# A change to a kernel

A Trainium2 kernel in raw Bass. Each change is traced through the code before it is run; then its result is given, and at the end why.

## The inputs

From the reference program:

~~~python
kernel_name = 'mk_prb_d4_jaxref_r8_4963f0'
~~~

The reference program's inputs, by name, type and shape:

~~~text
L0_attn_hidden_states: float32 [2, 2048, 128]
L0_attn_in_proj_w: float32 [128, 512]
L0_attn_conv_w: float32 [256, 4]
L0_attn_conv_b: float32 [256]
L0_attn_x_proj_w: float32 [256, 96]
L0_attn_dt_proj_w: float32 [64, 256]
L0_attn_dt_proj_b: float32 [256]
L0_attn_dt_ln_w: float32 [64]
L0_attn_b_ln_w: float32 [16]
L0_attn_c_ln_w: float32 [16]
L0_attn_A_log: float32 [256, 16]
L0_attn_D_skip: float32 [256]
L0_attn_out_proj_w: float32 [256, 128]
L0_attn_input_ln_w: float32 [128]
L0_attn_pre_moe_ln_w: float32 [128]
L0_attn_gate_w: float32 [128, 512]
L0_attn_up_w: float32 [128, 512]
L0_attn_down_w: float32 [512, 128]
L0_ffn_gate_w: float32 [32, 128]
L0_ffn_expert_gate: float32 [32, 64, 128]
L0_ffn_expert_up: float32 [32, 64, 128]
L0_ffn_expert_down: float32 [32, 128, 64]
L0_ffn_shared_gate_w: float32 [64, 128]
L0_ffn_shared_up_w: float32 [64, 128]
L0_ffn_shared_down_w: float32 [128, 64]
L1_attn_attention_mask: int32 [4, 512]
L1_attn_Wk: float32 [128, 128]
L1_attn_bk: float32 [128]
L1_attn_Wka: float32 [128, 128]
L1_attn_bka: float32 [128]
L1_attn_Wv: float32 [128, 128]
L1_attn_bv: float32 [128]
L1_attn_gamma: float32 [128]
L1_attn_beta: float32 [128]
L1_ffn_router_w: float32 [128, 4]
L1_ffn_router_b: float32 [4]
L1_ffn_load_balancer: float32 [4]
L1_ffn_sw_w1: float32 [128, 512]
L1_ffn_sw_w3: float32 [128, 512]
L1_ffn_sw_w2: float32 [512, 128]
L1_ffn_me_eq_w: float32 [128, 128]
L1_ffn_me_eq_b: float32 [128]
L1_ffn_me_wv: float32 [128, 128]
L1_ffn_me_bv: float32 [128]
L1_ffn_me_wo: float32 [128, 128]
L1_ffn_me_bo: float32 [128]
L1_ffn_me_c1w: float32 [128, 256]
L1_ffn_me_c1b: float32 [256]
L1_ffn_me_c2w: float32 [256, 128]
L1_ffn_me_c2b: float32 [128]
L1_ffn_ce_syn_w: float32 [128, 128]
L1_ffn_ce_syn_b: float32 [128]
L1_ffn_ce_wv: float32 [128, 128]
L1_ffn_ce_bv: float32 [128]
L1_ffn_ce_wo: float32 [128, 128]
L1_ffn_ce_bo: float32 [128]
L1_ffn_ce_n1g: float32 [128]
L1_ffn_ce_n1b: float32 [128]
L1_ffn_ce_f1w: float32 [128, 256]
L1_ffn_ce_f1b: float32 [256]
L1_ffn_ce_f2w: float32 [256, 128]
L1_ffn_ce_f2b: float32 [128]
L1_ffn_ce_n2g: float32 [128]
L1_ffn_ce_n2b: float32 [128]
L1_ffn_ce_gen_w: float32 [128, 128]
L1_ffn_ce_gen_b: float32 [128]
L1_ffn_ml_w1: float32 [128, 512]
L1_ffn_ml_b1: float32 [512]
L1_ffn_ml_w2: float32 [512, 128]
L1_ffn_ml_b2: float32 [128]
L2_attn_qkv_w: float32 [384, 128]
L2_attn_proj_w: float32 [128, 128]
L2_attn_proj_b: float32 [128]
L2_attn_curvature: float32 [1, 4, 1, 1]
L2_ffn_weight: float32 [128, 128]
L3_attn_Wq: float32 [128, 128]
L3_attn_bq: float32 [128]
L3_attn_Wk: float32 [128, 128]
L3_attn_bk: float32 [128]
L3_attn_Wv: float32 [128, 128]
L3_attn_bv: float32 [128]
L3_attn_Wo: float32 [128, 128]
L3_attn_bo: float32 [128]
L3_ffn_Wq: float32 [128, 512]
L3_ffn_Wkv: float32 [128, 1024]
L3_ffn_Ws: float32 [128, 8]
L3_ffn_Wo: float32 [8, 64, 128]
L3_ffn_bo: float32 [8, 128]
~~~

## The kernel

This version passes the check below. Parts that the changes do not touch are left out, as marked.

~~~python
from contextlib import ExitStack, contextmanager
import numpy as np
import concourse.bass as bass
from concourse import mybir
F32 = mybir.dt.float32
BF16 = mybir.dt.bfloat16
ALU = mybir.AluOpType
ACT = mybir.ActivationFunctionType
AX = mybir.AxisListType
B, S, D = 2, 2048, 128
T = B * S
CH = 512
NC = T // CH
CPB = S // CH
# ... lines 15 to 19 left out
        self.at, n = {}, 0
# ... lines 21 to 56 left out
class Scope:
# ... lines 58 to 70 left out
    def sb(self, name, shape, dt=F32):
        return self.stack.enter_context(self.nc.sbuf_tensor(f"{self.name}_{name}", shape, dt))
    def ps(self, name, shape, dt=F32):
        return self.stack.enter_context(self.nc.psum_tensor(f"{self.name}_{name}", shape, dt))
    def sem(self, name):
        self.sems.append(self.nc.alloc_semaphore(f"{self.name}_{name}"))
        return self.sems[-1]
def wait(eng, sem, value, alone=None):
    eng.wait_ge(sem, value)
    if alone is not None:
        eng.sem_inc(alone, 1)
class Steps:
    def __init__(self, eng, sem):
        self.eng, self.sem, self.base, self.k = eng, sem, 0, 0
# ... lines 85 to 90 left out
        base = self.base + self.k
# ... lines 92 to 95 left out
        self.base, self.k = base + n * per, 0
def load(nc, name, pairs):
    with Scope(nc, name) as sc:
        loaded = sc.sem("loaded")
        with nc.Block() as block:
            @block.sync
            def _(sp):
                for dst, src in pairs:
                    sp.dma_start(dst, src).then_inc(loaded, 16)
                sp.wait_ge(loaded, 16 * len(pairs))
# ... lines 106 to 111 left out
        ps = sc.ps("ps", [128, NC * CH])
# ... lines 113 to 115 left out
        act_waits, dve_waits = sc.sem("act_waits"), sc.sem("dve_waits")
# ... lines 117 to 119 left out
            def _(pe):
                if center:
                    with pe.Fori(0, NC) as c:
                        pe.matmul(cols(ps[0:mean_w.shape[1], :], c), mean_w, cols(src, c), start=True, stop=True).then_inc(mean_ready, 1)
                with pe.Fori(0, NC) as c:
                    wait(pe, squared, c + 1)
                    pe.matmul(cols(ps[0:mean_w.shape[1], :], c), mean_w, cols(sq, c), start=True, stop=True).then_inc(var_ready, 1)
# ... lines 127 to 157 left out
        ps = sc.ps("ps", [128, NC * CH])
        ready, act_done, dve_done = sc.sem("ready"), sc.sem("act_done"), sc.sem("dve_done")
        counts = {"act": 0, "dve": 0}
        before = []
# ... lines 162 to 167 left out
        def place(job, b, k):
            pad = job.get("pad", 0)
            return job["dst"][:, bass.ds(b * (S + pad) + k * CH + pad, CH)]
# ... lines 171 to 213 left out
def expert_blocks(nc, name, src, blocks, weights, dst, resid, bias=None):
# ... lines 215 to 219 left out
        w_ps, o_ps = sc.ps("w_ps", [128, 2, CH]), sc.ps("o_ps", [128, CH])
        g_sb, h_sb = sc.sb("g_sb", [128, 2, CH]), sc.sb("h_sb", [128, 2, CH])
        gate_ready, factors_ready = sc.sem("gate_ready"), sc.sem("factors_ready")
        act_done, hid_done, own = sc.sem("act_done"), sc.sem("hid_done"), sc.sem("dve_step")
        down_done, out_free, pe_waits = sc.sem("down_done"), sc.sem("out_free"), sc.sem("pe_waits")
# ... lines 225 to 278 left out
    pad, RING = K_CONV - 1, 8
    with Scope(nc, "inconv") as sc:
        ps = sc.ps("ps", [128, RING, CH])
        made, copied, conv_step, conv_done, silu_done = (sc.sem(n) for n in ("made", "copied", "conv_step", "conv_done", "silu_done"))
        def place(c, shift):
            return slice((c // CPB) * (S + pad) + (c % CPB) * CH + shift, (c // CPB) * (S + pad) + (c % CPB) * CH + shift + CH)
# ... lines 285 to 331 left out
        own, added = sc.sem("dve_step"), sc.sem("added")
# ... lines 333 to 435 left out
        g_ps, u_ps, w_ps, o_ps = (sc.ps(n, [128, CH]) for n in ("g_ps", "u_ps", "w_ps", "o_ps"))
# ... lines 437 to 442 left out
        pool_waits, dve_waits, act_waits = (sc.sem(n) for n in ("pool_waits", "dve_waits", "act_waits"))
# ... lines 444 to 523 left out
                def emit(g):
                    for n in range(NE):
                        decays(g, n)
                        if known(g, n, 1):
                            sigmoid(*at(g, n, 1))
# ... lines 529 to 536 left out
                def weigh(g, n):
                    lasting(c_copied, blk(g, n) + 2)
                    for k in range(2):
                        lasting(scanned, u(g, n, k) + 3)
                        lasting(hc_used, u(g, n, k) + 1)
                        pool.tensor_tensor(hC[:, k, :], h[:, k, :], c_sb[:, :], ALU.mult).then_inc(hc_ready, 1)
# ... lines 543 to 545 left out
                def emit(g):
                    for n in range(NE):
                        weigh(g, n)
                        if known(g, n, 1):
                            silu(*at(g, n, 1))
# ... lines 551 to 574 left out
                def keep(g, n, k):
                    wait(dve, scanned, u(g, n, k) + 3)
                    dve.tensor_copy(carry[:, n + k * D_STATE:n + k * D_STATE + 1], h[:, k, CH - 1:CH]).then_inc(carried, 1)
# ... lines 578 to 640 left out
def build(nc, io):
    Scope.ended = []
    with ExitStack() as top:
        def keep(name, shape, dt=F32):
            return top.enter_context(nc.sbuf_tensor(name, shape, dt))
# ... lines 646 to 693 left out
        mm = pe.matmul(ps[:, t * n:(t + 1) * n], src[:, t * 128:(t + 1) * 128], w, start=True, stop=True)
    return mm
def top_mask(dve, steps, score, sel, k, e, tri, gt, eq, rank):
    other = score.unsqueeze(2).to_broadcast([128, NT, e, e])
# ... lines 698 to 709 left out
        ps = sc.ps("ps", [128, T], BF16)
        own, parts_done, turned, copied = sc.sem("dve_step"), sc.sem("parts_done"), sc.sem("turned"), sc.sem("copied")
# ... lines 712 to 726 left out
            def _(pe):
                pe.wait_ge(parts_done, 1)
                for q in range(NT // per):
                    for t in range(q * per, (q + 1) * per):
                        mm = pe.transpose(ps[0:3 * e, t * 128:(t + 1) * 128], parts[:, t, :], ident_b)
                    mm.then_inc(turned, 1)
# ... lines 733 to 735 left out
        score, work = sc.sb("score", [128, NT, NE0]), sc.sb("work", [128, NT, NE0])
# ... lines 737 to 739 left out
        ps = sc.ps("ps", [128, NT * NE0])
        own, logits_ready, scored = sc.sem("dve_step"), sc.sem("logits_ready"), sc.sem("scored")
        maxed = sc.sem("maxed")
        with nc.Block() as block:
            @block.tensor
            def _(pe):
                router_logits(pe, ps, src, router, NE0).then_inc(logits_ready, 1)
            @block.scalar
            def _(act):
                act.wait_ge(logits_ready, 1)
                act.activation(score[:, :, :].rearrange("p t e -> p (t e)"), ps[:, :], ACT.Sigmoid).then_inc(scored, 1)
# ... lines 751 to 775 left out
        at = p.at["router"][0]
# ... lines 777 to 783 left out
        own, weighted, act_steps = sc.sem("dve_step"), sc.sem("weighted"), sc.sem("act_step")
# ... lines 785 to 816 left out
        top, total = sc.sb("top", [128, NT, 1]), sc.sb("total", [128, NT, 1])
        ps, b_ps = sc.ps("ps", [128, NT * NE1]), sc.ps("b_ps", [128, len(biases), NE1])
        b_sb = sc.sb("b_sb", [128, len(biases), NE1])
        biases_ready = sc.sem("biases_ready")
        own, logits_ready, shifted, exped = sc.sem("dve_step"), sc.sem("logits_ready"), sc.sem("shifted"), sc.sem("exped")
        with nc.Block() as block:
            @block.tensor
            def _(pe):
                for k, b in enumerate(biases):
                    mm = pe.matmul(b_ps[:, k, :], ones_row, b, start=True, stop=True)
                mm.then_inc(biases_ready, 1)
                router_logits(pe, ps, src, router, NE1).then_inc(logits_ready, 1)
            @block.scalar
            def _(act):
                act.wait_ge(shifted, 1)
                act.activation(ex[:, :, :], rank[:, :, :], ACT.Exp).then_inc(exped, 1)
# ... lines 833 to 854 left out
        w_ps, o_ps = sc.ps("w_ps", [128, 2, n, CH]), sc.ps("o_ps", [128, 2, CH])
        o_sb = sc.sb("o_sb", [128, 2, CH])
        spread, out_ready, out_copied = sc.sem("spread"), sc.sem("out_ready"), sc.sem("out_copied")
        own, done = sc.sem("dve_step"), sc.sem("done")
# ... lines 859 to 870 left out
            def _(act):
                for c in range(NC):
                    act.wait_ge(out_ready, c + 1)
                    if c >= 2:
                        act.wait_ge(done, c - 1)
                    act.activation(o_sb[:, c % 2, :], o_ps[:, c % 2, :], ACT.Identity, bias=bias).then_inc(out_copied, 1)
# ... lines 877 to 899 left out
        ps = sc.ps("ps", [128, 8, CH])
# ... lines 901 to 945 left out
HEADS, HD = 16, 8
N_DOT, N_HYP = 6, 4
ST = S // 128
# ... lines 949 to 952 left out
        ps = sc.ps("ps", [128, NT * n])
        made, copied = sc.sem("made"), sc.sem("copied")
        with nc.Block() as block:
            @block.tensor
            def _(pe):
                for t in range(NT):
                    mm = pe.matmul(ps[:, t * n:(t + 1) * n], src[:, t * 128:(t + 1) * 128], w, start=True, stop=True)
                    if t % per == per - 1:
                        mm.then_inc(made, 1)
            @block.scalar
            def _(act):
                for q in range(NT // per):
                    act.wait_ge(made, q + 1)
                    act.activation(dst[:, q * per:(q + 1) * per, :],
                                   ps[:, q * CH:(q + 1) * CH].rearrange("p (t n) -> p t n", n=n), ACT.Copy).then_inc(copied, 1)
# ... lines 968 to 977 left out
        turned, sq = sc.sb("turned", [128, 2, CH]), sc.sb("sq", [128, 2, CH])
# ... lines 979 to 990 left out
                def project(n):
                    j, c = steps_of[n]
                    if n >= 2:
                        pe.wait_ge(rotated, n - 1)
                    pe.matmul(a_ps[:, n % 2, :], jobs[j]["w"], cols(xn, c), start=True, stop=True)
                    pe.matmul(t_ps[:, n % 2, :], jobs[j]["ws"], cols(xn, c), start=True, stop=True).then_inc(projected, 1)
# ... lines 997 to 1093 left out
        turned_sb = sc.sb("turned", [128, 3, 2, 128], BF16)
        ps = sc.ps("ps", [128, 3, 2, 128], BF16)
        own, split, turned, copied, stored = (sc.sem(k) for k in ("dve_step", "split", "turned_", "copied", "stored"))
# ... lines 1097 to 1111 left out
            def _(pe):
                pe.wait_ge(split, 1)
                for q in range(3):
                    for k, (o, w) in enumerate(pieces):
                        mm = pe.transpose(ps[0:w, q, k, :], parts[:, q, o:o + w], ident_b)
                    mm.then_inc(turned, 1)
            @block.sync
            def _(sp):
                sp.wait_ge(copied, len(pieces))
                for q in range(3):
                    for k, (o, w) in enumerate(pieces):
                        sp.dma_start(dram[q, o:o + w, :], turned_sb[0:w, q, k, :]).then_inc(stored, 16)
                sp.wait_ge(stored, 48 * len(pieces))
Q_STACK, K_STACK = (0, 0, 0, 1, 1, 2), (0, 1, 2, 0, 1, 0)
NP = len(Q_STACK)
def load_stacks(sp, q_dst, k_dst, qd, kd, head, b, sem, rows=HD, at=0):
# ... lines 1128 to 1133 left out
def causal_pass(nc, name, loads, rows, pairs, head0, values, o_dram, z_dram, mask_b, ident_b, chain=None):
    nh = 2 * len(STEPS)
    SP_RING, P_RING = 3, 4
# ... lines 1137 to 1139 left out
        P = sc.sb("P", [128, P_RING, 2, CH])
        o_sb = sc.sb("o_sb", [128, S])
        s_ps, o_ps = sc.ps("s_ps", [128, SP_RING, 2, CH]), sc.ps("o_ps", [128, CH])
        loaded, v_ready = [sc.sem(f"loaded{hp}") for hp in range(pairs)], sc.sem("v_ready")
        scored, exped, summed = sc.sem("scored"), sc.sem("exped"), sc.sem("summed")
        o_copied, o_stored, pool_step = sc.sem("o_copied"), sc.sem("o_stored"), sc.sem("pool_step")
        alone, sp_waits = sc.sem("pool_waits"), sc.sem("sp_waits")
# ... lines 1147 to 1240 left out
def paired_pass(nc, name, loads, rows, pairs, head0, values, o_dram, z_dram, mask_b, ident_b, ext):
    nh = 2 * len(STEPS)
    SP_RING, P_RING, M_RING, PER_N = 2, 4, 3, 2
# ... lines 1244 to 1252 left out
        P = sc.sb("P", [128, P_RING, 2, CH])
        o_sb = sc.sb("o_sb", [128, 2, S])
        mu = sc.sb("mu", [128, 2, ST, CPB])
        s_ps, m_ps, o_ps = sc.ps("s_ps", [128, SP_RING, 2, CH]), sc.ps("m_ps", [128, M_RING, CH]), sc.ps("o_ps", [128, CH])
        loaded, m_loaded = [sc.sem("loaded0"), sc.sem("loaded1")], [sc.sem("m_loaded0"), sc.sem("m_loaded1")]
        v_ready, filled, cleared = sc.sem("v_ready"), sc.sem("filled"), sc.sem("cleared")
        scored, exped, summed = sc.sem("scored"), sc.sem("exped"), sc.sem("summed")
        m_scored, reduced, kept = sc.sem("m_scored"), sc.sem("reduced"), sc.sem("kept")
        o_copied, o_stored = sc.sem("o_copied"), [sc.sem("o_stored0"), sc.sem("o_stored1")]
        n_dma, m_dma = [0], [0]
        def half(c, n=64):
            return slice(64 * c, 64 * c + n)
# ... lines 1265 to 1521 left out
                def shift(n):
                    qc, _, lo = STEPS[n // 2]
                    half = n % 2
                    dve.wait_ge(logged, hp * nh + (n + 1))
                    dve.tensor_tensor(u[:, n % 4, :, lo:], u[:, n % 4, :, lo:], mb[:, qc, 2 * half:2 * half + 2, lo:],
                                      ALU.subtract).then_inc(shifted, 1)
# ... lines 1528 to 1567 left out
                def score(hp, n):
                    lo = STEPS[n // 2][2]
                    at = u[:, n % 4, :, lo:]
                    act.wait_ge(scaled, hp * nh + (n + 1))
                    steps(act.activation(at, at, ACT.Ln))
                    act.activation(at, at, ACT.Exp, scale=-1.0).then_inc(logged, 1)
# ... lines 1574 to 1591 left out
NH3, DH3, TOP3 = 8, 64, 3
def column_softmax_sums(nc, qd, kd, r_dram, xn, side_weights, side_dram):
    NHD, G, RING, E_RING, LAG = B * 16, 8, 3, 12, 11
    HALF = S // 2
    rows = NP * HD
    FIRST, LOOP = 2, 6
    N_LOOP = (NHD - FIRST) // LOOP
    with Scope(nc, "cs") as sc:
        q, k = sc.sb("q", [128, 2, S], BF16), sc.sb("k", [128, 2, S], BF16)
        E = sc.sb("E", [128, E_RING, 2, HALF])
        neg, z = sc.sb("neg", [128, 2, G, 2]), sc.sb("z", [128, 2, G, 2])
# ... lines 1603 to 1606 left out
        s_ps, r_ps, side_ps = sc.ps("s_ps", [128, RING, HALF]), sc.ps("r_ps", [128, CH]), sc.ps("side_ps", [128, CH])
# ... lines 1608 to 1610 left out
        SIDE_AT = {at + n: (kind, ((0,), (1,), (2, 3))[n]) for kind, at in enumerate((3, 7, 11)) for n in range(3)}
        loaded, r_stored = [sc.sem("loaded0"), sc.sem("loaded1")], [sc.sem("r_stored0"), sc.sem("r_stored1")]
        scored, maxed, exped = sc.sem("scored"), sc.sem("maxed"), sc.sem("exped")
        gap_ready, gap_exped, w_ready = sc.sem("gap_ready"), sc.sem("gap_exped"), sc.sem("w_ready")
        summed, r_copied, own, cleared = sc.sem("summed"), sc.sem("r_copied"), sc.sem("pool_step"), sc.sem("cleared")
# ... lines 1616 to 1618 left out
        class Segment:
# ... lines 1620 to 1627 left out
            def slot(self, t, ring, per_tile=1):
# ... lines 1629 to 1633 left out
        with nc.Block() as block:
            @block.sync
            def _(sp):
                def get(it, p):
                    head = it * 2 + p
# ... lines 1639 to 1672 left out
            def _(pe):
                def score(seg, t, h):
# ... lines 1675 to 1678 left out
                    for c in range(2):
                        half = slice(64 * c, 64 * c + 64)
# ... lines 1681 to 1695 left out
                def side(seg, e, kind, quarters):
# ... lines 1697 to 1702 left out
                    for j in quarters:
                        part = slice(j * 128, (j + 1) * 128)
# ... lines 1705 to 1708 left out
                def emit(seg):
# ... lines 1710 to 1717 left out
                last = Segment(N_LOOP - 1, LOOP)
# ... lines 1719 to 1721 left out
            def _(act):
                def emit(seg):
                    for t in seg.tiles():
# ... lines 1725 to 1732 left out
                        if t % ST in SIDE_AT and SIDE_AT[t % ST][1][-1] == 3:
                            kind, e = SIDE_AT[t % ST][0], t // ST
# ... lines 1735 to 1743 left out
            def _(pool):
# ... lines 1745 to 1754 left out
                def join(seg, n):
# ... lines 1756 to 1769 left out
                def emit(seg):
# ... lines 1771 to 1780 left out
            def _(dve):
# ... lines 1782 to 1796 left out
                def emit(seg):
                    for t in seg.tiles():
                        for h in range(2):
                            u, j, g = 2 * t + h, t % G, (t // G) % 2
                            dve.wait_ge(scored, seg.count(2 * ST, u + 1))
                            dve.tensor_reduce(neg[:, g, j, h:h + 1], s_ps[:, seg.slot(u, RING, 2), :], AX.X, ALU.max,
                                              negate=True).then_inc(maxed, 1)
# ... lines 1804 to 1813 left out
                last = Segment(N_LOOP - 1, LOOP)
                invert(last, LOOP * ST // G - 1)
                collect(last, LOOP - 1)
def embed_attention(nc, x, xn, C, W, io, qf, kf, vf):
    with Scope(nc, "l3a") as sc:
        qd = nc.dram_tensor("q3_parts", (3, 128, T), BF16).ap()
        kd = nc.dram_tensor("k3_parts", (3, 128, T), BF16).ap()
        r_dram = nc.dram_tensor("r3", (NT, S), F32).ap()
# ... lines 1822 to 1833 left out
        spread = r_dram.rearrange("e (c t) -> c e t", c=16)
# ... lines 1835 to 1838 left out
def route_top3(nc, src, router, tri, s):
    with Scope(nc, "route3") as sc:
        sel, rank = sc.sb("sel", [128, NT, NH3]), sc.sb("rank", [128, NT, NH3])
        gt, eq = (sc.sb(n, [128, NT, NH3, NH3]) for n in ("gt", "eq"))
        ps = sc.ps("ps", [128, NT * NH3])
        own, logits_ready, scored = sc.sem("dve_step"), sc.sem("logits_ready"), sc.sem("scored")
        with nc.Block() as block:
            @block.tensor
            def _(pe):
                router_logits(pe, ps, src, router, NH3).then_inc(logits_ready, 1)
            @block.scalar
            def _(act):
                act.wait_ge(logits_ready, 1)
                act.activation(s.rearrange("p t e -> p (t e)"), ps[:, :], ACT.Sigmoid).then_inc(scored, 1)
            @block.vector
            def _(dve):
                steps = Steps(dve, own)
                dve.wait_ge(scored, 1)
                top_mask(dve, steps, s, sel[:, :, :], TOP3, NH3, tri, gt[:, :, :, :], eq[:, :, :, :], rank[:, :, :])
                steps(dve.tensor_tensor(s, s, sel[:, :, :], ALU.mult))
def start_output(nc, x, s, bo, ident, acc):
    with Scope(nc, "start") as sc:
        sT = sc.sb("sT", [NH3, 2, 4, 128])
        s_ps, a_ps = sc.ps("s_ps", [128, 2, CH]), sc.ps("a_ps", [128, 2, 4, 128])
        turned, turned_sb, added = sc.sem("turned"), sc.sem("turned_sb"), sc.sem("added")
        copied = [sc.sem("copied0"), sc.sem("copied1")]
        with nc.Block() as block:
            @block.tensor
            def _(pe):
                def turn(q):
                    if q >= 2:
                        pe.wait_ge(turned_sb, q - 1)
                    for t in range(4):
                        mm = pe.transpose(s_ps[0:NH3, q % 2, t * 128:(t + 1) * 128], s[:, 4 * q + t, :], ident)
                    mm.then_inc(turned, 1)
                turn(0)
                for q in range(NT // 4):
                    if q + 1 < NT // 4:
                        turn(q + 1)
                    if q >= 2:
                        pe.wait_ge(copied[q % 2], q // 2)
                    pe.wait_ge(turned_sb, q + 1)
                    for t in range(4):
                        tile = 4 * q + t
                        pe.matmul(a_ps[:, q % 2, t, :], x[:, tile * 128:(tile + 1) * 128], ident, start=True, stop=False)
                        mm = pe.matmul(a_ps[:, q % 2, t, :], sT[:, q % 2, t, :], bo, start=False, stop=True)
                    mm.then_inc(added, 1)
            @block.vector
            def _(dve):
                for q in range(NT // 4):
                    dve.wait_ge(turned, q + 1)
                    if q >= 2:
                        dve.wait_ge(added, q - 1)
                    dve.tensor_copy(sT[:, q % 2, :, :].rearrange("p t n -> p (t n)"), s_ps[0:NH3, q % 2, :]).then_inc(turned_sb, 1)
            @block.scalar
            def _(act):
                for q in range(NT // 4):
# ... lines 1896 to 1944 stand in the diff
                def get(it, p):
                    at = bass.ds(it * DH3, DH3)
                    for c in range(2):
                        for dst, src in ((q, qd), (k, kd)):
                            sp.dma_start(dst[half(c), p, :], src[at, p * S:(p + 1) * S]).then_inc(loaded[p], 16)
                    sp.dma_start(v[:, p, :, :].rearrange("p t d -> p (t d)"),
                                 vd[bass.ds(it, 1), :, p * ST * DH3:(p + 1) * ST * DH3].rearrange("h p n -> (h p) n")).then_inc(loaded[p], 16)
                get(0, 0)
                get(0, 1)
                with sp.Fori(0, NH3 - 1) as it:
                    for p in range(2):
                        wait(sp, weighed, it * N + (p + 1) * (N // 2), sp_waits)
# ... lines 1957 to 2068 stand in the diff
                        if u == 1:
                            if not (first and quad == 0):
                                wait(pool, zs_ready, it * QUADS + quad, pool_waits)
                            pool.tensor_tensor(psum[:, :, :], P[:, (g - 1) % RING, :, :], P[:, g % RING, :, :], ALU.add).then_inc(pooled, 2)
                        else:
                            wait(pool, pooled, it * N + g, pool_waits)
                            pool.tensor_tensor(psum[:, :, :], psum[:, :, :], P[:, g % RING, :, :], ALU.add).then_inc(pooled, 1)
                        if u == UNITS - 1:
                            if not (first and quad < 2):
                                pool.wait_ge(z_ready, it * QUADS + (quad - 1))
                            wait(pool, pooled, it * N + (g + 1), pool_waits)
                            pool.tensor_tensor(zs[:, quad % 2, :], psum[:, 0, :], psum[:, 1, :], ALU.add).then_inc(zs_ready, 1)
                heads(pool, emit)
# ... lines 2082 to 2152 stand in the diff
        parts = sc.sb("parts", [128, 2, 3, T], BF16)
        rest = sc.sb("rest", [128, 4, CH])
        ps = sc.ps("ps", [128, 4, CH])
        made, high, rested, mid, low = (sc.sem(n) for n in ("made", "high", "rested", "mid", "low"))
        stored = [sc.sem("stored0"), sc.sem("stored1")]
        steps = [(j, c) for j in range(len(jobs)) for c in range(NC)]
        with nc.Block() as block:
            @block.tensor
            def _(pe):
                for n, (j, c) in enumerate(steps):
                    if n >= 4:
                        pe.wait_ge(rested, n - 3)
                    pe.matmul(ps[:, n % 4, :], jobs[j][0], cols(xn, c), start=True, stop=True).then_inc(made, 1)
            @block.scalar
            def _(act):
                def middle(n):
                    j, c = steps[n]
                    act.wait_ge(rested, n + 1)
                    act.activation(parts[:, j % 2, 1, c * CH:(c + 1) * CH], rest[:, n % 4, :], ACT.Copy).then_inc(mid, 1)
                for n, (j, c) in enumerate(steps):
                    if c == 0 and j >= 2:
                        act.wait_ge(stored[j % 2], n_stores * (j // 2))
                    act.wait_ge(made, n + 1)
                    act.activation(parts[:, j % 2, 0, c * CH:(c + 1) * CH], ps[:, n % 4, :],
                                   ACT.Copy if jobs[j][2] is None else ACT.Identity, scale=jobs[j][1],
                                   **({} if jobs[j][2] is None else dict(bias=jobs[j][2]))).then_inc(high, 1)
# ... lines 2179 to 2182 left out
            def _(dve):
                def last(n):
                    j, c = steps[n]
                    dve.wait_ge(mid, n + 1)
                    at = slice(c * CH, (c + 1) * CH)
                    dve.tensor_tensor(parts[:, j % 2, 2, at], rest[:, n % 4, :], parts[:, j % 2, 1, at], ALU.subtract).then_inc(low, 1)
                for n, (j, c) in enumerate(steps):
# ... lines 2190 to 2196 left out
                    if n >= 2:
                        last(n - 2)
# ... lines 2199 to 2220 left out
            def _(sp):
                for dst, src in pairs:
                    sp.dma_start(dst, src).then_inc(stored, 16)
                sp.wait_ge(stored, 16 * len(pairs))
# ... lines 2225 to 2229 left out
            def _(dve):
                for n, other in enumerate(others):
                    if n:
                        dve.wait_ge(added, n)
                    dve.tensor_tensor(dst[:, :], dst[:, :], other, ALU.add).then_inc(added, 1)
def mamba(nc, x, xn, C, io, wT):
    pm, pf = PACKS["m"], PACKS["f"]
    with Scope(nc, "mamba") as sc:
        pad = K_CONV - 1
        xs, zs = sc.sb("xs", [128, 2, T]), sc.sb("zs", [128, 2, T])
# ... lines 2240 to 2276 left out
def layouts(i):
# ... lines 2278 to 2313 left out
    head = np.arange(128) // HD
# ... lines 2315 to 2329 left out
    l3 = dict(a3, FWq=i["L3_ffn_Wq"], FWk=i["L3_ffn_Wkv"][:, :512], FWv=i["L3_ffn_Wkv"][:, 512:], Ws=i["L3_ffn_Ws"],
              wo2=np.concatenate([wo, wo], axis=1).transpose(1, 0, 2), bo3=i["L3_ffn_bo"])
# ... lines 2332 to 2354 left out
    for row, block, columns in ones:
# ... lines 2356 to 2369 left out
~~~

## The check

Each version is built for the chip and then run in the instruction-level simulator with its race detector on. The run must end, and the outputs must be finite and agree with the reference within bounds. A version can fail by a data race, a semaphore race, a deadlock, NaN or inf, wrong values, a read of memory that it has not written, or a refusal by the build. The simulator fills memory that was never written with NaN and refuses most reads of bytes that still belong to an earlier tile.

## Change 1, to the kernel above

~~~diff
--- before.py
+++ after.py
@@ -1896,49 +1896,51 @@
                     act.wait_ge(added, q + 1)
                     act.activation(acc[:, 4 * q:4 * q + 4, :], a_ps[:, q % 2, :, :], ACT.Copy).then_inc(copied[q % 2], 1)
 def dense_attention(nc, qd, kd, vd, s, wo2, ident, acc):
-    QUADS, UNITS, AHEAD, NEXT, RING, SLOTS = 2 * CPB, 8, 12, 2, 8, 3
-    N = QUADS * UNITS
+    QUADS, UNITS, AHEAD, NEXT, RING, SLOTS = 2 * CPB, 8, 12, 2, 16, 2
+    N, PER_MAX = QUADS * UNITS, UNITS - 2
     with Scope(nc, "da") as sc:
         q, k = sc.sb("q", [128, 2, S]), sc.sb("k", [128, 2, S])
         v = sc.sb("v", [128, 2, ST, DH3])
         P = sc.sb("P", [128, RING, 2, CH])
-        mx, neg = sc.sb("mx", [128, 2, 4, 2]), sc.sb("neg", [128, 2, 4])
-        lift = sc.sb("lift", [128, 2, CH])
+        run, top = sc.sb("run", [128, 2, 2, CH]), sc.sb("top", [128, 2, CH])
+        neg = sc.sb("neg", [128, 2, 4])
         ones_f = sc.sb("ones_f", [128, 2])
         psum, zs = sc.sb("psum", [128, 2, CH]), sc.sb("zs", [128, 2, CH])
         rz, w = sc.sb("rz", [128, 4]), sc.sb("w", [128, 2, 4])
         o_sb = sc.sb("o_sb", [128, 2, CH])
-        s_ps = sc.ps("s_ps", [128, SLOTS, 2, CH])
+        s_ps, lift = sc.ps("s_ps", [128, SLOTS, 2, CH]), sc.ps("lift", [128, 2, CH])
         o_ps, x_ps = sc.ps("o_ps", [128, CH]), sc.ps("x_ps", [128, CH])
         loaded, cleared = [sc.sem("loaded0"), sc.sem("loaded1")], sc.sem("cleared")
-        neg_ready, spread, lifted = sc.sem("neg_ready"), sc.sem("spread"), sc.sem("lifted")
-        scored, taken, exped, weighed, pooled = sc.sem("scored"), sc.sem("taken"), sc.sem("exped"), sc.sem("weighed"), sc.sem("pooled")
+        scored, copied, maxed, joined = sc.sem("scored"), sc.sem("copied"), sc.sem("maxed"), sc.sem("joined")
+        turned, neg_ready, spread, shifted = sc.sem("turned"), sc.sem("neg_ready"), sc.sem("spread"), sc.sem("shifted")
+        exped, weighed, pooled = sc.sem("exped"), sc.sem("weighed"), sc.sem("pooled")
         zs_ready, z_ready, z_read = sc.sem("zs_ready"), sc.sem("z_ready"), sc.sem("z_read")
         o_copied, y_ready, y_added = sc.sem("o_copied"), sc.sem("y_ready"), sc.sem("y_added")
         own, alone, sp_waits, pool_waits = sc.sem("dve_step"), sc.sem("dve_waits"), sc.sem("sp_waits"), sc.sem("pool_waits")
+        act_waits, pe_waits = sc.sem("act_waits"), sc.sem("pe_waits")
         N_DMA = 5
         def half(c):
             return slice(64 * c, 64 * c + 64)
-        def units(last):
-            every = [[("max", g + AHEAD), ("exp", g + NEXT), ("exp", g + NEXT + 1), ("max", g + AHEAD + 1)] for g in range(0, N, 2)]
-            return [[u for u in step if u[1] < N or not last] for step in every]
-        START = [("max", g) for g in range(AHEAD)] + [("exp", g) for g in range(NEXT)]
-        PER = sum(len(step) for step in units(False))
-        def made_by(it, last, unit):
-            place = {u: n for n, u in enumerate(u for step in units(last) for u in step)}
-            if unit in place:
-                return it * PER + (len(START) + place[unit] + 1)
-            if isinstance(it, int) and it == 0:
-                return START.index(unit) + 1
-            early = sum(units(False), []).index((unit[0], unit[1] + N))
-            return it * PER + (len(START) + early - PER + 1)
+        def reach(eng, sem, value, alone=None):
+            if not isinstance(value, int) or value > 0:
+                wait(eng, sem, value, alone)
+        def unit(it, g):
+            return it * N + g
+        def place(g):
+            return g % N // (N // 2), g % N // UNITS, g % UNITS
+        def quad_of(it, g):
+            return it * QUADS + g // UNITS
+        def maxima_through(it, g):
+            return quad_of(it, g) * PER_MAX + max(g % UNITS - 1, 0)
         def heads(eng, emit):
-            emit(0, True, False)
+            emit(0, range(-AHEAD, N, 2), N * NH3)
             with eng.Fori(1, NH3 - 1) as it:
-                emit(it, False, False)
-            emit(NH3 - 1, False, True)
-        def before(it, quad):
-            return (it, quad - 1) if quad else (it - 1, QUADS - 1)
+                emit(it, range(0, N, 2), N * NH3)
+            emit(NH3 - 1, range(0, N, 2), N)
+        def scored_in(g, limit):
+            return [x for x in (g + AHEAD, g + AHEAD + 1) if x < limit]
+        def exped_in(g, limit):
+            return [x for x in (g + NEXT, g + NEXT + 1) if 0 <= x < limit]
         with nc.Block() as block:
             @block.sync
             def _(sp):
@@ -1957,112 +1959,109 @@
                         get(it + 1, p)
             @block.tensor
             def _(pe):
-                def scores(it, n, kind, g, slot):
-                    it, g = (it, g) if g < N else (it + 1, g - N)
-                    p, quad = g // (N // 2), g // UNITS
-                    if kind == "max" and g % (N // 2) == 0:
-                        pe.wait_ge(loaded[p], (it + 1) * (16 * N_DMA))
-                    if not (isinstance(n, int) and n < SLOTS):
-                        pe.wait_ge(taken, n - (SLOTS - 1))
+                def score(it, g):
+                    p, quad, u = place(g)
+                    if g % (N // 2) == 0:
+                        pe.wait_ge(loaded[p], (it + g // N + 1) * (16 * N_DMA))
+                    reach(pe, copied, unit(it, g - SLOTS + 1))
                     for c in range(2):
-                        if kind == "max":
-                            tile, part = (quad % CPB) * 4 + g % UNITS // 2, 2 * (g % 2) + c
-                            mm = pe.matmul(s_ps[:, slot, c, :], q[half(c), p, tile * 128:(tile + 1) * 128],
-                                           k[half(c), p, part * CH:(part + 1) * CH], start=True, stop=True)
-                        else:
-                            kt = 2 * (g % UNITS) + c
-                            mm = pe.matmul(s_ps[:, slot, c, :], k[half(c), p, kt * 128:(kt + 1) * 128],
-                                           q[half(c), p, (quad % CPB) * CH:(quad % CPB + 1) * CH], start=True, stop=True)
+                        kt = 2 * u + c
+                        mm = pe.matmul(s_ps[:, g % SLOTS, c, :], k[half(c), p, kt * 128:(kt + 1) * 128],
+                                       q[half(c), p, (quad % CPB) * CH:(quad % CPB + 1) * CH], start=True, stop=True)
                     mm.then_inc(scored, 1)
                 def weigh(it, g):
-                    p, quad, u = g // (N // 2), g // UNITS, g % UNITS
-                    pe.wait_ge(exped, it * N + (g + 1))
-                    if u == 0 and not (isinstance(it, int) and it * QUADS + quad == 0):
-                        pe.wait_ge(o_copied, it * QUADS + quad)
+                    p, quad, u = place(g)
+                    pe.wait_ge(exped, unit(it, g + 1))
+                    if u == 0:
+                        reach(pe, o_copied, quad_of(it, g))
                     for c in range(2):
                         mm = pe.matmul(o_ps[half(c), :], v[:, p, 2 * u + c, :], P[:, g % RING, c, :], start=(u == 0), stop=(u == UNITS - 1))
                     mm.then_inc(weighed, 1)
-                def spread_maxima(it, quad):
-                    pe.wait_ge(neg_ready, it * QUADS + (quad + 1))
-                    if not (isinstance(it, int) and it * QUADS + quad < 2):
-                        pe.wait_ge(y_added, it * QUADS + (quad - 1))
+                def turn(it, g):
+                    n = quad_of(it, g)
+                    pe.wait_ge(joined, n + 1)
+                    reach(pe, shifted, (n - 1) * UNITS)
                     for t in range(4):
-                        mm = pe.transpose(x_ps[:, t * 128:(t + 1) * 128], neg[:, quad % 2, t:t + 1].to_broadcast([128, 128]), ident)
+                        at = slice(t * 128, (t + 1) * 128)
+                        mm = pe.transpose(lift[:, g // UNITS % 2, at], top[:, g // UNITS % 2, at], ident)
+                    mm.then_inc(turned, 1)
+                def spread_maxima(it, g):
+                    pe.wait_ge(neg_ready, quad_of(it, g) + 1)
+                    for t in range(4):
+                        mm = pe.transpose(lift[:, g // UNITS % 2, t * 128:(t + 1) * 128],
+                                          neg[:, g // UNITS % 2, t:t + 1].to_broadcast([128, 128]), ident)
                     mm.then_inc(spread, 1)
-                def z_sums(it, quad, last=False):
-                    if last:
-                        pe.wait_ge(y_added, it * QUADS + quad)
-                    else:
-                        pe.wait_ge(lifted, it * QUADS + (quad + 2))
-                    pe.wait_ge(zs_ready, it * QUADS + (quad + 1))
+                def z_sums(it, g):
+                    n = quad_of(it, g)
+                    reach(pe, y_added, n)
+                    pe.wait_ge(zs_ready, n + 1)
                     for t in range(4):
-                        mm = pe.matmul(x_ps[:, 2 * t:2 * t + 2], zs[:, quad % 2, t * 128:(t + 1) * 128], ones_f[:, :], start=True, stop=True)
+                        mm = pe.matmul(x_ps[:, 2 * t:2 * t + 2], zs[:, g // UNITS % 2, t * 128:(t + 1) * 128], ones_f[:, :], start=True, stop=True)
                     mm.then_inc(z_ready, 1)
-                def project(it, quad):
-                    pe.wait_ge(z_read, it * QUADS + (quad + 1))
-                    pe.wait_ge(o_copied, it * QUADS + (quad + 1))
+                def project(it, g):
+                    n = quad_of(it, g)
+                    pe.wait_ge(z_read, n + 1)
+                    pe.wait_ge(o_copied, n + 1)
                     for t in range(4):
-                        mm = pe.matmul(x_ps[:, t * 128:(t + 1) * 128], o_sb[:, quad % 2, t * 128:(t + 1) * 128],
-                                       wo2[:, bass.ds(it * 128, 128)], start=True, stop=True)
+                        mm = pe.matmul(x_ps[:, t * 128:(t + 1) * 128], o_sb[:, g // UNITS % 2, t * 128:(t + 1) * 128],
+                                       wo2[:, bass.ds((it + g // N) * 128, 128)], start=True, stop=True)
                     mm.then_inc(y_ready, 1)
-                def emit(it, first, last):
-                    if first:
-                        pe.wait_ge(cleared, 1)
-                        for n, (kind, g) in enumerate(START):
-                            if (kind, g) == ("exp", 0):
-                                spread_maxima(it, 0)
-                            scores(it, n, kind, g, n % SLOTS)
-                    n = 0
-                    for g, step in zip(range(0, N, 2), units(last)):
-                        quad, u = g // UNITS, g % UNITS
-                        lag = not (first and quad == 0)
-                        for kind, unit in step:
-                            late = 1 if n < 2 else 0
-                            scores(it, it * PER + (len(START) + n + late), kind, unit, n % SLOTS)
-                            n += 1
-                        weigh(it, g)
-                        weigh(it, g + 1)
-                        if u == 0 and lag:
-                            z_sums(*before(it, quad))
-                        if u == 2 and lag:
-                            project(*before(it, quad))
-                        if u == 4 and not (last and quad == QUADS - 1):
-                            spread_maxima(*((it, quad + 1) if quad + 1 < QUADS else (it + 1, 0)))
-                    if last:
-                        z_sums(it, QUADS - 1, True)
-                        project(it, QUADS - 1)
+                def emit(it, steps, limit):
+                    for g in steps:
+                        u = g % UNITS
+                        first = isinstance(it, int) and it == 0
+                        if u == 4 and g >= -4 and g - 2 + AHEAD < limit:
+                            turn(it, g - 4 + UNITS)
+                        for x in scored_in(g, limit):
+                            score(it, x)
+                        if g >= 0:
+                            weigh(it, g)
+                            weigh(it, g + 1)
+                        if u == 0 and (g > 0 or not first and g == 0):
+                            z_sums(it, g - UNITS)
+                        if u == 2 and (g > 2 or not first and g == 2):
+                            project(it, g - 2 - UNITS)
+                        if u == 4 and g >= -4 and g - 2 + AHEAD < limit:
+                            spread_maxima(it, g - 4 + UNITS)
+                pe.wait_ge(cleared, 1)
                 heads(pe, emit)
+                z_sums(NH3 - 1, N - UNITS)
+                project(NH3 - 1, N - UNITS)
             @block.scalar
             def _(act):
-                def exp(it, last, g):
-                    act.wait_ge(taken, made_by(it, last, ("exp", g)))
+                def keep(it, g):
+                    if g % UNITS < 2:
+                        act.wait_ge(scored, unit(it, g + 1))
+                    else:
+                        act.wait_ge(maxed, maxima_through(it, g))
+                    reach(act, weighed, unit(it, g - RING + 1))
+                    reach(act, pooled, unit(it, g - RING + 1))
+                    act.activation(P[:, g % RING, :, :], s_ps[:, g % SLOTS, :, :], ACT.Copy).then_inc(copied, 1)
+                def exp(it, g):
+                    act.wait_ge(shifted, unit(it, g + 1))
                     act.activation(P[:, g % RING, :, :], P[:, g % RING, :, :], ACT.Exp).then_inc(exped, 1)
-                def copy_lift(it, quad):
-                    act.wait_ge(spread, it * QUADS + (quad + 1))
-                    act.activation(lift[:, quad % 2, :], x_ps[:, :], ACT.Copy).then_inc(lifted, 1)
-                def copy_o(it, quad):
-                    act.wait_ge(weighed, it * N + (quad + 1) * UNITS)
-                    if not (isinstance(it, int) and it * QUADS + quad < 2):
-                        act.wait_ge(y_ready, it * QUADS + (quad - 1))
-                    act.activation(o_sb[:, quad % 2, :], o_ps[:, :], ACT.Copy).then_inc(o_copied, 1)
-                def emit(it, first, last):
-                    if first:
-                        copy_lift(it, 0)
+                def copy_o(it, g):
+                    n = quad_of(it, g)
+                    act.wait_ge(weighed, unit(it, g + UNITS))
+                    reach(act, y_ready, n - 1)
+                    act.activation(o_sb[:, g // UNITS % 2, :], o_ps[:, :], ACT.Copy).then_inc(o_copied, 1)
+                def emit(it, steps, limit):
+                    for g in steps:
+                        first = isinstance(it, int) and it == 0
+                        for x in scored_in(g, limit):
+                            keep(it, x)
+                        if g % UNITS == 0 and (g > 0 or not first and g == 0):
+                            copy_o(it, g - UNITS)
+                        for x in exped_in(g, limit):
+                            exp(it, x)
+                heads(act, emit)
+                copy_o(NH3 - 1, N - UNITS)
+            @block.gpsimd
+            def _(pool):
+                def emit(it, steps, limit):
                     for g in range(N):
                         quad, u = g // UNITS, g % UNITS
-                        exp(it, last, g)
-                        if u == 1 and not (first and quad == 0):
-                            copy_o(*before(it, quad))
-                        if u == 7 and not (last and quad == QUADS - 1):
-                            copy_lift(*((it, quad + 1) if quad + 1 < QUADS else (it + 1, 0)))
-                    if last:
-                        copy_o(it, QUADS - 1)
-                heads(act, emit)
-            @block.gpsimd
-            def _(pool):
-                def emit(it, first, last):
-                    for g in range(N):
-                        quad, u = g // UNITS, g % UNITS
+                        first = isinstance(it, int) and it == 0
                         if u == 0:
                             continue
                         pool.wait_ge(exped, it * N + (g + 1))
@@ -2082,71 +2081,78 @@
             @block.vector
             def _(dve):
                 dve.memset(ones_f[:, :], 1.0).then_inc(cleared, 1)
-                steps = Steps(dve, own)
-                PER_QUAD = 1
-                def maxima(it, g, made, slot):
-                    dve.wait_ge(scored, made)
-                    dve.tensor_reduce(mx[:, g // UNITS % 2, g % UNITS // 2, g % 2:g % 2 + 1], s_ps[:, slot, :, :].rearrange("p c n -> p (c n)"),
-                                      AX.X, ALU.max, negate=True).then_inc(taken, 1)
-                def join(it, quad, made):
-                    wait(dve, taken, made, alone)
-                    if not (isinstance(it, int) and it * QUADS + quad < 2):
-                        dve.wait_ge(spread, it * QUADS + (quad - 1))
-                    dve.tensor_reduce(neg[:, quad % 2, :], mx[:, quad % 2, :, :], AX.X, ALU.min).then_inc(neg_ready, 1)
-                def shift(it, g, made, slot):
-                    quad = g // UNITS
-                    dve.wait_ge(scored, made)
+                steps_done = Steps(dve, own)
+                def maxima(it, g):
+                    u = g % UNITS
+                    if u < 2:
+                        return
+                    dve.wait_ge(scored, unit(it, g + 1))
+                    if u < 4:
+                        wait(dve, copied, unit(it, g - 1))
+                        other = P[:, (g - 2) % RING, :, :]
+                    else:
+                        wait(dve, maxed, quad_of(it, g) * PER_MAX + (u - 3))
+                        other = run[:, u % 2, :, :]
+                    dve.tensor_tensor(run[:, u % 2, :, :], s_ps[:, g % SLOTS, :, :], other, ALU.max).then_inc(maxed, 1)
+                def join(it, g):
+                    n = quad_of(it, g)
+                    wait(dve, maxed, n * PER_MAX + PER_MAX)
+                    steps_done(dve.tensor_tensor(run[:, 0, :, :], run[:, 0, :, :], run[:, 1, :, :], ALU.max))
+                    reach(dve, turned, n - 1)
+                    dve.tensor_tensor(top[:, g // UNITS % 2, :], run[:, 0, 0, :], run[:, 0, 1, :], ALU.max).then_inc(joined, 1)
+                def negate(it, g):
+                    n = quad_of(it, g)
+                    dve.wait_ge(turned, n + 1)
+                    reach(dve, spread, n - 1)
+                    dve.tensor_reduce(neg[:, g // UNITS % 2, :], lift[:, g // UNITS % 2, :].rearrange("p (t k) -> p t k", t=4),
+                                      AX.X, ALU.max, negate=True).then_inc(neg_ready, 1)
+                def shift(it, g):
                     if g % UNITS == 0:
-                        dve.wait_ge(lifted, it * QUADS + (quad + 1))
-                    if not (isinstance(it, int) and it * N + g < RING):
-                        dve.wait_ge(weighed, it * N + (g - RING + 1))
-                        dve.wait_ge(pooled, it * N + (g - RING + 1))
-                    dve.tensor_tensor(P[:, g % RING, :, :], s_ps[:, slot, :, :], lift[:, quad % 2, :].unsqueeze(1).to_broadcast([128, 2, CH]),
-                                      ALU.add).then_inc(taken, 1)
-                def weights(it, quad):
-                    dve.wait_ge(z_ready, it * QUADS + (quad + 1))
+                        dve.wait_ge(spread, quad_of(it, g) + 1)
+                    at = P[:, g % RING, :, :]
+                    dve.wait_ge(copied, unit(it, g + 1))
+                    dve.tensor_tensor(at, at, lift[:, g // UNITS % 2, :].unsqueeze(1).to_broadcast([128, 2, CH]), ALU.add).then_inc(shifted, 1)
+                def weights(it, g):
+                    n, quad = quad_of(it, g), g // UNITS % QUADS
+                    head = it + g // N
+                    dve.wait_ge(z_ready, n + 1)
                     dve.reciprocal(rz[:, :], x_ps[:, 0:8:2]).then_inc(z_read, 1)
-                    wait(dve, z_read, it * QUADS + (quad + 1), alone)
-                    p, first_tile = quad // CPB, (quad // CPB) * ST + (quad % CPB) * 4
-                    steps(dve.tensor_tensor(w[:, quad % 2, :].unsqueeze(2), rz[:, :].unsqueeze(2),
-                                            s[:, first_tile:first_tile + 4, bass.ds(it, 1)], ALU.mult))
-                def add(it, quad):
-                    dve.wait_ge(y_ready, it * QUADS + (quad + 1))
+                    wait(dve, z_read, n + 1, alone)
+                    tile = (quad // CPB) * ST + (quad % CPB) * 4
+                    steps_done(dve.tensor_tensor(w[:, quad % 2, :].unsqueeze(2), rz[:, :].unsqueeze(2),
+                                                 s[:, tile:tile + 4, bass.ds(head, 1)], ALU.mult))
+                def add(it, g):
+                    quad = g // UNITS % QUADS
+                    dve.wait_ge(y_ready, quad_of(it, g) + 1)
                     first_tile = (quad // CPB) * ST + (quad % CPB) * 4
                     for t in range(4):
                         tile = acc[:, first_tile + t, :]
                         ins = dve.scalar_tensor_tensor(out=tile, in0=x_ps[:, t * 128:(t + 1) * 128], scalar=w[:, quad % 2, t:t + 1], in1=tile,
                                                        op0=ALU.mult, op1=ALU.add)
                     ins.then_inc(y_added, 1)
-                def take(it, kind, g, made, slot):
-                    it, g = (it, g) if g < N else (it + 1, g - N)
-                    if kind == "max":
-                        maxima(it, g, made, slot)
-                        if g % UNITS == UNITS - 1:
-                            join(it, g // UNITS, made)
-                    else:
-                        shift(it, g, made, slot)
-                def emit(it, first, last):
-                    if first:
-                        for n, (kind, g) in enumerate(START):
-                            take(it, kind, g, n + 1, n % SLOTS)
-                    n = 0
-                    for g, step in zip(range(0, N, 2), units(last)):
-                        quad, u = g // UNITS, g % UNITS
-                        if u == 2 and not (first and quad == 0):
-                            weights(*before(it, quad))
-                        if u == 4 and not (first and quad == 0):
-                            add(*before(it, quad))
-                        for kind, unit in step:
-                            take(it, kind, unit, it * PER + (len(START) + n + 1), n % SLOTS)
-                            n += 1
-                    if last:
-                        weights(it, QUADS - 1)
-                        add(it, QUADS - 1)
-                def counted(it, first, last):
-                    steps.base, steps.k = (0, 0) if first else (it * (PER_QUAD * QUADS) - 1, 0)
-                    emit(it, first, last)
-                heads(dve, counted)
+                PER_HEAD = 2 * QUADS
+                def emit(it, steps, limit):
+                    first = isinstance(it, int) and it == 0
+                    if not first:
+                        steps_done.base, steps_done.k = it * PER_HEAD, 0
+                    for g in steps:
+                        u = g % UNITS
+                        lag = g >= UNITS or not first
+                        for x in scored_in(g, limit):
+                            maxima(it, x)
+                        if u == 2 and g + AHEAD < limit:
+                            join(it, g + AHEAD - 6)
+                        if u == 2 and g > 0 and lag:
+                            weights(it, g - 2 - UNITS)
+                        if u == 4 and g >= -4 and g - 2 + AHEAD < limit:
+                            negate(it, g - 4 + UNITS)
+                        if u == 4 and g > 0 and lag:
+                            add(it, g - 4 - UNITS)
+                        for x in exped_in(g, limit):
+                            shift(it, x)
+                heads(dve, emit)
+                weights(NH3 - 1, N - UNITS)
+                add(NH3 - 1, N - UNITS)
 def project_parts(nc, name, xn, jobs):
     n_stores = 16 * len(jobs[0][3])
     with Scope(nc, name) as sc:
~~~

### Trace

1. Hunks in order.
 - Constants: CPB = 4, so QUADS = 8 and N = 64. RING goes 8→16, SLOTS 3→2, PER_MAX = 6.
 - Buffers: `mx` and the SBUF `lift` go. `run`, `top` and a PSUM `lift` arrive. `s_ps` shrinks.
 - Semaphores: `lifted` and `taken` go. `copied`, `maxed`, `joined`, `turned`, `shifted` arrive, plus unused `act_waits` and `pe_waits`.
 - Helpers: `heads` now passes step ranges and a limit.
 - PE: one `score` per unit instead of two, plus `turn`. `spread_maxima` writes `lift`.
 - ACT: `keep` copies scores to `P`, and the lift copy goes.
 - Pool: new signature only.
 - DVE: `maxima`, `join`, `negate` and an in-place `shift`; new step base.

2. Space. PSUM: `s_ps` 2·2 banks, `lift` 2, `o_ps` 1, `x_ps` 1, which makes 8 of 8. SBUF per partition in `da`: q 16, k 16, v 8, P 64, run 8, top 4, psum 4, zs 4, o_sb 4 = 128 KiB plus small tiles. The Trainium skill (SBUF) gives about 208 KiB usable, so 80 KiB remain for outer tensors. `acc` and `x` at 16 KiB each fit; the full list is in omitted lines, so no exact total can be formed.

3. Does the maximum cover every key? Unit u holds key tiles 2u and 2u+1, with queries on the free axis. u=2 gives `run[0] = max(s2, P0)` and u=3 gives `run[1] = max(s3, P1)`. Units 4 to 7 fold into `run[u % 2]`. `join` merges the two runs, then the two c halves. `turn` puts queries on partitions, `negate` reduces over 128 keys per t, and `spread_maxima` broadcasts -max along the queries. All 16 tiles enter, and `shift` adds the right vector.

4. Score slots. `reach(pe, copied, unit(it, g - SLOTS + 1))`: unit 2 waits copied ≥ 1, unit 3 waits ≥ 2. Can DVE still be reading the slot? `keep` for u≥2 waits `maxed ≥ quad*6 + u-1`, and the maximum of unit u is exactly increment u-1 of its quad (u=2→1, u=7→6). Thus copied implies the DVE read ended. The same wait keeps ACT and DVE off one bank together, which the PSUM page of the Trainium skill calls an error even between reads. For u<2 DVE does not read the slot at all. This closes.

5. Same-engine reads in `maxima`. u=2, g=2: waits copied ≥ 1, so P0 is written. u=4 waits maxed ≥ quad*6+1, the write of run[0]; u=5 waits +2, the write of run[1]. `join` waits for 6(n+1). Its first operation goes through `steps_done`. The body of `Steps` is partly omitted, but elsewhere `steps(act.activation(at, at, ACT.Ln))` is followed directly by a read of `at`, so it waits after issue. Can the next quad's u=2 overwrite run[0] while `top` is computed? Before it comes `negate`, waiting `turned ≥ n+1`, which follows `joined ≥ n+1`. Ordered.

6. Step counts. Head 0: joins at g=-6,2,...,58 are 9; weights at g=10,...,58 are 7; total 16. A middle head has 8+8. `PER_HEAD = 2 * QUADS` = 16, so bases 16, 32, ..., 112 agree. In the last head joins need g+12<64, so g=2..50, seven of them, ending with `join(it, 56)`, quad 7. The following weights, the one after `heads` included, simply continue the count.

7. `lift` banks. `turn` n writes bank n%2 after `shifted ≥ (n-1)*8`, meaning quads through n-2 are shifted. DVE meanwhile reads only bank (n-1)%2. `spread_maxima` overwrites after `neg_ready ≥ n+1`, and `shift` waits `spread ≥ n+1`. `top` is reused after `turned ≥ n-1`, `neg` after `spread ≥ n-1`. Each is the release of quad n-2. Operands: fp32 transposes to fp32 PSUM, and each DVE instruction has one PSUM tensor input at most. Legal.

8. `P` ring. `keep(x)` waits weighed and pooled ≥ x-15, so unit x-16 is consumed. Pool adds 2 at u=1, covering unit u=0 only when its sum is done, so no early release. The slot then goes copy → shift (copied ≥ g+1) → exp (shifted ≥ g+1) → weigh and Pool (exped ≥ g+1). Is the older DVE read of P0 by `maxima` before shift 0? It is earlier in the DVE queue, and shift 0 waits for `spread`, which depends on all maxima of the quad. Closed.

9. `x_ps` and output. `z_sums` n waits y_added ≥ n and zs_ready ≥ n+1; `project` waits z_read and o_copied ≥ n+1. `o_sb` reuse waits y_ready ≥ n-1. `w[n%2]` is rewritten after z_ready n+1, which follows add n-1. In head it≥1, g=2 calls `weights(it, -8)`: n = 8it-1, quad 7, head it-1. `project` takes `it + (-8)//64` = it-1. `copy_o(it, -8)` waits weighed ≥ 64it. All correct.

10. Start-up for a cycle. g=-12..-6 scores units 0..7; DVE joins at -6. PE at -4 turns (joined 1), then scores 8 and 9; score 8 needs copied ≥ 7, whose maxima are all served. DVE at -4 skips maxima 8, 9 and negates; PE spreads. At -2 DVE shifts 0, 1 and ACT exponentiates them; at 0 PE weighs 0, 1.

11. Middle trip, head it, g=8: PE scores 20, 21; score 21 waits for unit 19, kept by ACT a step before. `weigh` 8 waits for `copy_o` 0, which ACT issues after keeps 20, 21; those need only the scores and maxima just issued, weighed ≥ 6 and pooled ≥ 6. g=10: PE scores 22, 23 before `project`; DVE does maxima 22, 23, joins quad 2, then weights, giving z_read. g=12: PE turns quad 2 (joined 3, shifted ≥ 8, met at step 4), DVE negates, then adds using y_ready from step 10. No wait points forward in a loop.

12. Pool: zs of quad m waits z_ready ≥ m-1, given at step 8(m-1), before unit 8m+7 is exponentiated at step 8m+4. Its u=1 path still waits on zs_ready. `first` is now computed inside, same meaning as before.

13. Last head: turn, spread and negate need g<54, so g=52 handles quad 7. Scores stop at g=50, exps at g=60. Final z_sums, project, copy_o, weights and add sit outside the loop. Loads: unit 64 at step 52 waits loaded[0], whose DMA waits weighed ≥ 32, already met. Unit 32 of head 1, scored at g=20, waits for a load gated by weighed ≥ 64. Met.

14. The new DVE waits omit the `alone` increment. Its purpose is not shown; `keep` in the mamba code waits the same way on `scanned`. Values and single incrementing engines hold without it. Some risk stays here and in the unseen SBUF total.

15. No fault was met. The riskiest new access is PE reusing a score slot read by both DVE and ACT; `act.wait_ge(maxed, maxima_through(it, g))` followed by `copied` closes it. The forecast is that the version passes.

Verdict before the run: it passes the check (chance of passing: 77 in 100).

### Result

The version passed the check. It also gave the right result on a Trainium2 chip.

## Why change 1 passed

A near version failed with a data race:

~~~text
PsumBankConflict: PSUM bank conflict (core 0): DVE READ(da_s_ps) and the earlier Activation READ(da_s_ps) both use PSUM bank 0, partitions 0-31, and nothing orders them: the earlier instruction is Activation instruction #4291 and engine DVE is only synchronized with Activation instructions through #4289.
Prior Instruction I-31508 : ACT Activation wait:S[da_scored]>=3 out=[dt.float32@da_P_set+2048:[[16384, 128], [1, 1024]]] in=[dt.float32@da_s_ps_set:[[2048, 128], [1, 1024]], 0, 1, 0] func=ActivationFunctionType.Copy  update:S[da_copied]++1
[cut]
~~~

From that version to this one:

~~~diff
--- before.py
+++ after.py
@@ -1931,5 +1931,5 @@
         def quad_of(it, g):
             return it * QUADS + g // UNITS
-        def maxima_before(it, g):
+        def maxima_through(it, g):
             return quad_of(it, g) * PER_MAX + max(g % UNITS - 1, 0)
         def heads(eng, emit):
@@ -1965,5 +1965,4 @@
                         pe.wait_ge(loaded[p], (it + g // N + 1) * (16 * N_DMA))
                     reach(pe, copied, unit(it, g - SLOTS + 1))
-                    reach(pe, maxed, maxima_before(it, g - SLOTS))
                     for c in range(2):
                         kt = 2 * u + c
@@ -2032,5 +2031,8 @@
             def _(act):
                 def keep(it, g):
-                    act.wait_ge(scored, unit(it, g + 1))
+                    if g % UNITS < 2:
+                        act.wait_ge(scored, unit(it, g + 1))
+                    else:
+                        act.wait_ge(maxed, maxima_through(it, g))
                     reach(act, weighed, unit(it, g - RING + 1))
                     reach(act, pooled, unit(it, g - RING + 1))
~~~

`maxima` (DVE) and `keep` (ACT) both read the same score slot for every unit with u ≥ 2. In the near version both waited on `scored`, and nothing ordered them. The message shows it at unit 2: ACT waits `scored >= 3`, reads `s_ps` slot 0 and writes `P` at element 2048, ring slot 2. DVE is synchronized only through #4289. That fits `wait(dve, copied, unit(it, g - 1))`, which for g = 2 is copied ≥ 1, the copy of unit 0; #4291 is unit 2's copy. The DVE read is likely `maxima` of unit 2, since the message does not print it.

The rule is on the PSUM page of the Trainium skill: two engines may not touch one bank × quadrant at once, reads against reads included. The message agrees.

This version has `act.wait_ge(maxed, maxima_through(it, g))`. For unit 2 of quad 0 that is maxed ≥ 1, exactly its own maximum, so ACT starts after DVE ended. Units with u < 2 have no DVE read of the slot.

It also makes `reach(pe, copied, unit(it, g - SLOTS + 1))` enough for PE to reuse a slot: copied now implies the maximum was taken, so the separate PE wait on `maxed` could go. The near version's failure on a chip was not run.

The trace in hindsight. The forecast was right. Step 4 decided it: it tied the `maxed` wait to increment u-1 of the quad and noted that reads against reads collide, which is the near version's fault. Recounting gives 8 PSUM banks, 128 KiB for the large `da` tiles, 9 joins plus 7 weights in head 0, 16 steps per later head until the last, and the -8 index reaching the previous head. Step 2 left the outer SBUF total open and step 5 inferred part of `Steps` from another use; the clean build settles the space. Step 14's doubt over the dropped `alone` increments is settled for the checker by the pass, and the separate chip run gave the right result.

To carry over. When a second engine starts reading a PSUM slot that another engine also reads, look for a wait between the two readers themselves, not just from each to the matmul. Then check that the release PE waits for implies both reads have ended.
